# A change to a kernel

A Trainium2 kernel in Tile for eight cores. Each change is traced through the code before it is run; then its result is given, and at the end why.

## The inputs

From the reference program:

~~~python
kernel_name = 'mk_macaron_d1_jaxref_r4_ecf8da'
~~~

The reference program's inputs, by name, type and shape, before any split over the cores:

~~~text
L0_attn_x: bfloat16 [2, 1024, 512]
L0_attn_w_q: bfloat16 [512, 512]
L0_attn_w_k: bfloat16 [512, 512]
L0_attn_w_v: bfloat16 [512, 512]
L0_attn_w_o: bfloat16 [512, 512]
L0_ffn_weight: bfloat16 [512, 512]
L0_ffn_bias: bfloat16 [512]
L0_ffn_ln_gamma: bfloat16 [512]
L0_ffn_ln_beta: bfloat16 [512]
~~~

## The kernel

This version passes the check below.

~~~python
import numpy as np
import ml_dtypes
import concourse.bass as bass
import concourse.tile as tile
from concourse import mybir
from concourse.libnrt import ArmIdentity
from concourse.kernels.custom_comms.operand import get_peer_info
BF = mybir.dt.bfloat16
F32 = mybir.dt.float32
I16 = mybir.dt.int16
I32 = mybir.dt.int32
AF = mybir.ActivationFunctionType
AL = mybir.AluOpType
AX = mybir.AxisListType
ET = mybir.EngineType
SHIFT = 35.0
L_LO = 1e-25
L_HI = 1e33
SCALE = float(1.0 / np.sqrt(32.0))
def input_shard_spec():
    heads = (("core_b", "hbm"), None)
    return {
        "L0_attn_x": ("core_a", None, None),
        "L0_attn_w_q": heads,
        "L0_attn_w_k": heads,
        "L0_attn_w_v": heads,
    }
def _constants():
    ident = np.eye(128, dtype=np.float32)
    t = np.arange(1024, dtype=np.float32)
    inv = (1.0 / 10000.0 ** (np.arange(0, 32, 2, dtype=np.float32) / np.float32(32))).astype(np.float32)
    fr = np.outer(t, inv)
    emb = np.concatenate([fr, fr], -1)
    cos = np.tile(np.cos(emb).T, (4, 1))
    sin = np.tile(np.sin(emb).T, (4, 1))
    bf = ml_dtypes.bfloat16
    return (
        ident.astype(bf),
        np.concatenate([cos, sin], 1).astype(np.float32),
    )
_BY = {}
for _k in range(128):
    _a = ArmIdentity(_k, n=128)
    _BY[_a.logical] = _a
def _peer(arm, r):
    dst = _BY[arm.logical - arm.logical % 8 + r].pa
    return get_peer_info(arm.pa, dst)
def kernel(tc, ins, outs):
    nc = tc.nc
    ident_np, trig_np = _constants()
    cst_d = nc.inline_tensor(ident_np, name="cst_tab")
    trig_d = nc.inline_tensor(trig_np, name="trig_tab")
    x_d = ins["L0_attn_x"][0]
    out_d = outs[0]
    with (
        tc.sbuf_pool(name="cpool", bufs=1) as cp,
        tc.sbuf_pool(name="wpool", bufs=1) as wp,
        tc.sbuf_pool(name="stat", bufs=4) as sp,
        tc.sbuf_pool(name="work", bufs=3) as wk,
        tc.sbuf_pool(name="probs", bufs=4) as pb,
        tc.psum_pool(name="psum", bufs=2) as pp,
    ):
        gat = [cp.tile([128, 4, 4, 128], BF, name=f"gat{t}") for t in range(2)]
        PW = [128, 64, 64]
        crecv = [cp.tile([128, 4, PW[p]], BF, name=f"crecv{p}") for p in range(3)]
        yrecv = [cp.tile([PW[p], 8, 512], BF, name=f"yrecv{p}") for p in range(3)]
        pid = nc.sync.partition_id()
        with tc.collective(
            replica_groups=[list(range(8))],
            shared_outs=[b[:] for b in (*gat, *crecv, *yrecv)],
            sems=11,
        ) as cc:
            g_sem, c_sem, y_sem = cc.sems[0:2], cc.sems[2:5], (cc.sems[5:7], cc.sems[7:9], cc.sems[9:11])
            def group_send(jobs):
                total = set()
                for arm in tc.SwitchCoreId([ET.Pool], n=128):
                    me = arm.logical % 8
                    g = me // 4 * 4
                    for dst_of, src_of, sem, _ in jobs:
                        inc = 0
                        for d in (1, 2, 3, 0):
                            r = g + (me % 4 + d) % 4
                            info = _peer(arm, r)
                            cc.remote_dma(
                                dst_of(me % 4), src_of(r % 4), remote_sem=sem,
                                pid=info.peer_pid, routing_id=info.peer_routing_id,
                                dma_engine_mask=info.peer_dma_mask,
                            )
                            inc += bin(info.peer_dma_mask).count("1")
                        total.add(inc)
                assert len(total) == 1, total
                inc = total.pop()
                for k, (_, _, sem, bufs) in enumerate(jobs):
                    cc.wait_inc(sem, inc, acquire=bufs, expected_ns=2200)
            wf = wp.tile([128, 4, 512], BF, name="wf")
            wv_ = ins["L0_ffn_weight"].rearrange("(o p) f -> p o f", p=128)
            cst = cp.tile([128, 128], BF, name="cst")
            nc.scalar.dma_start(out=wf[:, 0:2, :], in_=wv_[:, 0:2, :])
            nc.scalar.dma_start(out=cst[:], in_=cst_d[:, :])
            nc.scalar.dma_start(out=wf[:, 2:4, :], in_=wv_[:, 2:4, :])
            gb = cp.tile([8, 128], BF, name="gb")
            nc.scalar.dma_start(out=gb[0:4, :], in_=ins["L0_ffn_ln_gamma"].rearrange("(a p) -> a p", p=128))
            nc.scalar.dma_start(out=gb[4:8, :], in_=ins["L0_ffn_ln_beta"].rearrange("(a p) -> a p", p=128))
            nc.scalar.preload_act_table_set("natural_log_exp_and_others")
            xs = cp.tile([128, 2, 512], BF, name="xs")
            j = pid % 4
            nc.sync.dma_start(out=xs[:, 0, :], in_=x_d[bass.ds(j * 128, 128), :])
            nc.sync.dma_start(out=xs[0:64, 1, :], in_=x_d[bass.ds(j * 64 + 512, 64), :])
            nc.sync.dma_start(out=xs[64:128, 1, :], in_=x_d[bass.ds(j * 64 + 768, 64), :])
            brow0 = cp.tile([1, 512], BF, name="brow0")
            nc.sync.dma_start(out=brow0[:], in_=ins["L0_ffn_bias"].rearrange("(a p) -> a p", a=1))
            wqkv = wp.tile([128, 3, 512], BF, name="wqkv")
            for i, n in enumerate(("L0_attn_w_k", "L0_attn_w_q", "L0_attn_w_v")):
                nc.sync.dma_start(out=wqkv[:, i, :], in_=ins[n][:, :])
            trig = cp.tile([128, 2, 1024], F32, name="trig")
            tv = trig_d[:, :].rearrange("p (a t) -> p a t", a=2)
            for c in range(2):
                nc.sync.dma_start(out=trig[:, :, 512 * c : 512 * c + 512], in_=tv[:, :, 512 * c : 512 * c + 512])
            wo = wp.tile([128, 4, 512], BF, name="wo")
            nc.sync.dma_start(out=wo[:], in_=ins["L0_attn_w_o"].rearrange("(o p) f -> p o f", p=128))
            ident = cst[:, 0:128]
            ones_f = cp.tile([128, 128], F32, name="ones_f")
            nc.vector.memset(ones_f[:], 1.0)
            ones_b = cp.tile([128, 128], BF, name="ones_b")
            nc.vector.memset(ones_b[:], 1.0)
            eps2 = cp.tile([128, 1], F32, name="eps2")
            nc.vector.memset(eps2[:], 1e-10)
            eps1 = cp.tile([128, 1], F32, name="eps1")
            nc.vector.memset(eps1[:], 1e-5)
            nshift = cp.tile([128, 1], F32, name="nshift")
            nc.vector.memset(nshift[:], -SHIFT)
            vaug = cp.tile([128, 8, 4, 33], BF, name="vaug")
            nc.gpsimd.memset(vaug[:, :, :, 32:33], 1.0)
            def ln_stats(src, scale, eps):
                n = src.shape[0]
                st = sp.tile([n, 6], F32, name="st", tag=f"st{n}")
                mv = sp.tile([n, 2], F32, name="mv", tag=f"mv{n}")
                nc.vector.bn_stats(st[:], src)
                nc.vector.bn_aggr(mv[:], st[:])
                lnv = sp.tile([n, 1], F32, name="lnv", tag=f"lnv{n}")
                rs = sp.tile([n, 1], F32, name="rs", tag=f"rs{n}")
                nc.scalar.activation(lnv[:], mv[:, 1:2], AF.Ln, bias=eps[0:n], scale=scale)
                nc.scalar.activation(rs[:], lnv[:], AF.Exp, scale=-0.5)
                return mv, rs
            def normed(src, mv, rs, tag):
                n = src.shape[0]
                xn = wk.tile([n, 512], BF, name="xn", tag=f"{tag}{n}", bufs=2)
                nc.vector.tensor_scalar(
                    out=xn[:], in0=src, scalar1=mv[:, 0:1], scalar2=rs[:], op0=AL.subtract, op1=AL.mult
                )
                return xn
            def transposed(xn, tag="m"):
                n = xn.shape[0]
                ps = pp.tile([128, 4, n], BF, name="t_ps", tag=tag)
                for ft in range(4):
                    nc.tensor.transpose(ps[:, ft, :], xn[:, ft * 128 : ft * 128 + 128], ident[0:n, 0:n])
                return ps
            asum = cp.tile([128, 3], F32, name="asum")
            junk = wk.tile([128, 1024], BF, name="junk", tag="junk", bufs=1)
            nc.scalar.activation(
                junk[:], wf[:, 0:2, :].rearrange("p a f -> p (a f)"), AF.Abs, accum_out=asum[:, 0:1]
            )
            nc.scalar.activation(junk[:, 0:512], wf[:, 2, :], AF.Abs, accum_out=asum[:, 1:2])
            nc.vector.tensor_reduce(
                out=asum[:, 2:3], in_=wf[:, 3, :], axis=AX.X, op=AL.add, apply_absolute_value=True
            )
            mv0, rs0 = ln_stats(xs[:, 0, :], 1.0 + 1e-5, eps2)
            wt_ps = [pp.tile([128, 2, 512], BF, name="wt_ps", tag="big") for _ in range(2)]
            for o in range(4):
                for ft in range(4):
                    nc.tensor.transpose(
                        wt_ps[ft // 2][:, ft % 2, o * 128 : o * 128 + 128],
                        wf[:, o, ft * 128 : ft * 128 + 128], ident,
                    )
            gb_ps = pp.tile([128, 8], BF, name="gb_ps", tag="m")
            nc.tensor.transpose(gb_ps[:], gb[:], cst[0:8, 0:8])
            gcol = cp.tile([128, 8], F32, name="gcol")
            nc.vector.tensor_scalar(out=gcol[:], in0=gb_ps[:], scalar1=0.5, scalar2=None, op0=AL.mult)
            tot = pp.tile([128, 512], F32, name="tot", tag="m")
            for o in range(3):
                nc.tensor.matmul(tot[:, 0:1], ones_f[:], asum[:, o : o + 1], start=(o == 0), stop=(o == 2))
            winv = cp.tile([128, 2], F32, name="winv")
            nc.vector.tensor_scalar(
                out=winv[:, 0:1], in0=tot[:, 0:1], scalar1=float(1.0 / (512 * 512)), scalar2=1e-5,
                op0=AL.mult, op1=AL.add,
            )
            nc.vector.reciprocal(winv[:, 1:2], winv[:, 0:1])
            wti = wp.tile([128, 4, 512], I16, name="wti")
            wt = wp.tile([128, 4, 512], BF, name="wt")
            wtg = wp.tile([128, 4, 512], BF, name="wtg")
            nc.scalar.activation(wti[:, 3, :], wt_ps[1][:, 1, :], AF.Copy, scale=winv[:, 1:2])
            for ft in range(3):
                nc.vector.tensor_scalar(
                    out=wti[:, ft, :], in0=wt_ps[ft // 2][:, ft % 2, :], scalar1=winv[:, 1:2], scalar2=None,
                    op0=AL.mult,
                )
            for ft in range(4):
                eng = nc.vector if ft < 2 else nc.gpsimd
                eng.tensor_scalar(
                    out=wt[:, ft, :], in0=wti[:, ft, :], scalar1=-1.0, scalar2=1.0, op0=AL.max, op1=AL.min
                )
            brow = cp.tile([1, 512], BF, name="brow")
            nc.vector.tensor_scalar(out=brow[:], in0=brow0[:], scalar1=0.5, scalar2=None, op0=AL.mult)
            x1 = cp.tile([128, 2, 512], BF, name="x1")
            xn2t = [cp.tile([128, 4, 128], BF, name=f"xn2t{t}") for t in range(2)]
            stats = [(mv0, rs0), None]
            for t in range(2):
                mv, rs = stats[t] or ln_stats(xs[:, t, :], 1.0 + 1e-5, eps2)
                xt_ps = transposed(normed(xs[:, t, :], mv, rs, "xn"))
                xt = wk.tile([128, 4, 128], BF, name="xt", tag="xt", bufs=2)
                for ft in range(4):
                    if ft % 2 == 0:
                        nc.scalar.activation(
                            xt[:, ft, :], xt_ps[:, ft, :], AF.Identity, scale=gcol[:, ft : ft + 1],
                            bias=gcol[:, 4 + ft : 5 + ft],
                        )
                    else:
                        nc.vector.tensor_scalar(
                            out=xt[:, ft, :], in0=xt_ps[:, ft, :], scalar1=gcol[:, ft : ft + 1],
                            scalar2=gcol[:, 4 + ft : 5 + ft], op0=AL.mult, op1=AL.add,
                        )
                y = pp.tile([128, 512], F32, name="y", tag="o")
                nc.tensor.matmul(y[:], ident, xs[:, t, :], start=True, stop=False)
                nc.tensor.matmul(y[:], ones_b[0:1, :], brow[:], start=False, stop=False)
                for ft in range(4):
                    nc.tensor.matmul(y[:], xt[:, ft, :], wt[:, ft, :], start=False, stop=(ft == 3))
                mv, rs = ln_stats(y[:], 1.0, eps1)
                xt2_ps = transposed(normed(y[:], mv, rs, "xn2"))
                nc.vector.tensor_copy(xn2t[t][:], xt2_ps[:])
                nc.scalar.copy(x1[:, t, :], y[:])
            wT = wp.tile([128, 3, 4, 128], BF, name="wT")
            wR = wp.tile([128, 2, 4, 128], BF, name="wR")
            for i in range(3):
                w_ps = transposed(wqkv[:, i, :])
                nc.scalar.copy(wT[:, i], w_ps[:])
                if i < 2:
                    src = wT[:, i].rearrange("p f (h a k) -> p (f h) a k", a=2, k=16)
                    dst = wR[:, i].rearrange("p f (h a k) -> p (f h) a k", a=2, k=16)
                    nc.gpsimd.tensor_scalar(
                        out=dst[:, :, 0, :], in0=src[:, :, 1, :], scalar1=-1.0, scalar2=None, op0=AL.mult
                    )
                    nc.gpsimd.tensor_copy(dst[:, :, 1, :], src[:, :, 0, :])
            group_send(
                [(lambda s, t=t: gat[t][:, s], lambda r, t=t: xn2t[t][:], g_sem[t], [gat[t][:]]) for t in range(2)]
            )
            qk = [cp.tile([128, 1024], BF, name="kT"), cp.tile([128, 1024], BF, name="qT")]
            kT, qT = qk
            def proj(which, c):
                ps = pp.tile([128, 2, 512], F32, name="pj", tag="big")
                tmp = wk.tile([128, 2, 512], F32, name="tmp", tag="tmp")
                for a, w in enumerate((wT, wR)):
                    for ft in range(4):
                        nc.tensor.matmul(
                            ps[:, a, :], w[:, which, ft, :], gat[c][:, :, ft, :], start=(ft == 0), stop=(ft == 3)
                        )
                    src, dst, tr = ps[:, a, :], tmp[:, a, :], trig[:, a, c * 512 : c * 512 + 512]
                    if c == 1:
                        src = src.rearrange("p (j h n) -> p h j n", j=4, h=2)
                        dst = dst.rearrange("p (h j n) -> p h j n", j=4, h=2)
                        tr = tr.rearrange("p (h j n) -> p h j n", j=4, h=2)
                    nc.vector.tensor_tensor(out=dst, in0=src, in1=tr, op=AL.mult)
                eng = nc.gpsimd if which == 0 else nc.vector
                eng.tensor_tensor(
                    out=qk[which][:, c * 512 : c * 512 + 512], in0=tmp[:, 0, :], in1=tmp[:, 1, :], op=AL.add
                )
            def vproj(c):
                ps = pp.tile([128, 4, 128], F32, name="vps", tag="m")
                for k in range(4):
                    for ft in range(4):
                        if c == 0:
                            nc.tensor.matmul(
                                ps[:, k, :], gat[0][:, k, ft, :], wT[:, 2, ft, :], start=(ft == 0), stop=(ft == 3)
                            )
                            continue
                        for b in range(2):
                            nc.tensor.matmul(
                                ps[64 * b : 64 * b + 64, k, :],
                                gat[1][:, 2 * (k % 2) + b, ft, 64 * (k // 2) : 64 * (k // 2) + 64],
                                wT[:, 2, ft, :], start=(ft == 0), stop=(ft == 3),
                            )
                nc.scalar.copy(
                    vaug[:, 4 * c : 4 * c + 4, :, 0:32], ps[:].rearrange("p k (h d) -> p k h d", h=4)
                )
            PIECES = [[(0, 1), (2, 3)], [(4, 5)], [(6, 7)]]
            ctxT = [cp.tile([128, 256 * len(g)], BF, name=f"ctxT{p}") for p, g in enumerate(PIECES)]
            o_tiles = {}
            def chunks(grp):
                kts = list(range(grp[1] + 1))
                out = []
                while kts:
                    n = 3 if len(kts) == 3 else 2
                    if len(kts) == 2 and grp[0] == 0:
                        n = 2
                    out.append(kts[:n])
                    kts = kts[n:]
                if len(out) > 1 and len(out[-1]) == 1:
                    out[-2:] = [out[-2] + out[-1]]
                return out
            def attn_units(grp, lo=0, hi=99):
                if grp not in o_tiles:
                    o_tiles[grp] = [pp.tile([128, 2, 4, 33], F32, name="o_ps", tag="o"), 0]
                o_ps = o_tiles[grp][0]
                total = 4 * sum(q + 1 for q in grp)
                units = [(kts, pair) for kts in chunks(grp) for pair in range(2)]
                for kts, pair in units[lo:hi]:
                    s_ps = pp.tile([128, 2, 512], F32, name="s_ps", tag="big")
                    segs = []
                    col = 0
                    for kt in kts:
                        qs = [q for q in grp if q >= kt]
                        n = 128 * len(qs)
                        for hh in range(2):
                            h = 2 * pair + hh
                            hp = slice(32 * h, 32 * h + 32)
                            nc.tensor.matmul(
                                s_ps[:, hh, col : col + n], kT[hp, kt * 128 : kt * 128 + 128],
                                qT[hp, qs[0] * 128 : qs[0] * 128 + n], start=True, stop=True,
                            )
                        for q in qs:
                            segs.append((kt, q, col))
                            col += 128
                    pt = pb.tile([128, 2, 512], BF, name="pt", tag="pt")
                    nc.scalar.activation(
                        pt[:, :, 0:col], s_ps[:, :, 0:col], AF.Exp, bias=nshift[:], scale=SCALE
                    )
                    for kt, q, c0 in segs:
                        if kt == q:
                            nc.gpsimd.memset(pt[64:128, :, c0 : c0 + 64], 0.0)
                    for kt, q, c0 in segs:
                        for hh in range(2):
                            h = 2 * pair + hh
                            k = o_tiles[grp][1]
                            nc.tensor.matmul(
                                o_ps[:, grp.index(q), h, :], pt[:, hh, c0 : c0 + 128], vaug[:, kt, h, :],
                                start=(k == 0), stop=(k == total - 1),
                            )
                            o_tiles[grp][1] += 1
            def to_ctx(cq, dst):
                n = cq.shape[1]
                c_ps = pp.tile([128, n, 128], BF, name="c_ps", tag="m")
                for i in range(n):
                    nc.tensor.transpose(c_ps[:, i, :], cq[:, i, :], ident)
                nc.vector.tensor_copy(dst.rearrange("p (n t) -> p n t", n=n), c_ps[:])
            def normalise(p):
                grps = PIECES[p]
                cnt = pp.tile([1, 8], F32, name="cnt", tag="m")
                for i, grp in enumerate(grps):
                    o_ps = o_tiles[grp][0]
                    ls = o_ps[:, :, :, 32:33]
                    lc = sp.tile([128, 2, 4, 1], F32, name="lc", tag="lc")
                    nc.vector.tensor_scalar(
                        out=lc[:], in0=ls, scalar1=L_HI, scalar2=L_LO, op0=AL.min, op1=AL.max
                    )
                    rl = sp.tile([128, 2, 4, 1], F32, name="rl", tag="rl")
                    nc.vector.reciprocal(rl[:], lc[:])
                    cq = wk.tile([128, 2, 4, 32], BF, name="cq", tag="cq")
                    nc.vector.tensor_tensor(
                        out=cq[:], in0=o_ps[:, :, :, 0:32], in1=rl[:].to_broadcast([128, 2, 4, 32]), op=AL.mult
                    )
                    eq = sp.tile([128, 2, 4, 1], BF, name="eq", tag="eq")
                    nc.vector.tensor_tensor(out=eq[:], in0=lc[:], in1=ls, op=AL.is_equal)
                    nc.tensor.matmul(
                        cnt[:], ones_b[:, 0:1], eq[:].rearrange("p a b c -> p (a b c)"),
                        start=(i == 0), stop=(i == len(grps) - 1),
                    )
                    to_ctx(cq[:].rearrange("p a h d -> p a (h d)"), ctxT[p][:, 256 * i : 256 * i + 256])
                tot8 = sp.tile([1, 1], F32, name="tot8", tag="tot8")
                nc.vector.tensor_reduce(out=tot8[:], in_=cnt[:], axis=AX.X, op=AL.add)
                flag = sp.tile([1, 1], I32, name="flag", tag="flag")
                nc.vector.tensor_scalar(
                    out=flag[:], in0=tot8[:], scalar1=float(1024 * len(grps)) - 0.5, scalar2=None, op0=AL.is_lt
                )
                return flag
            def exact(p):
                for i, q in enumerate(q for g in PIECES[p] for q in g):
                    cqs = wk.tile([128, 1, 128], BF, name="cqs", tag="cqs", bufs=2)
                    nk = 128 * (q + 1)
                    qc = slice(128 * q, 128 * q + 128)
                    for h in range(4):
                        hp = slice(32 * h, 32 * h + 32)
                        s2 = pp.tile([128, 1024], F32, name="s2", tag="big")
                        for k0 in range(0, nk, 512):
                            k1 = min(k0 + 512, nk)
                            nc.tensor.matmul(s2[:, k0:k1], qT[hp, qc], kT[hp, k0:k1], start=True, stop=True)
                        mx = sp.tile([128, 3], F32, name="mx", tag="mx", bufs=2)
                        nc.vector.memset(mx[:, 1:2], -3.0e38)
                        nc.vector.tensor_reduce(out=mx[:, 0:1], in_=s2[:, 0 : nk - 64], axis=AX.X, op=AL.max)
                        nc.vector.tensor_reduce(
                            out=mx[64:128, 1:2], in_=s2[64:128, nk - 64 : nk], axis=AX.X, op=AL.max
                        )
                        nc.vector.tensor_tensor(out=mx[:, 2:3], in0=mx[:, 0:1], in1=mx[:, 1:2], op=AL.max)
                        dg = wk.tile([128, 128], BF, name="dg", tag="dg", bufs=2)
                        nc.vector.tensor_scalar(
                            out=dg[:], in0=ident, scalar1=mx[:, 2:3], scalar2=-1.0, op0=AL.mult, op1=AL.mult
                        )
                        st = pp.tile([128, 1024], F32, name="sT", tag="big")
                        for kt in range(q + 1):
                            kc = slice(128 * kt, 128 * kt + 128)
                            nc.tensor.matmul(st[:, kc], kT[hp, kc], qT[hp, qc], start=True, stop=False)
                            nc.tensor.matmul(st[:, kc], ones_b[:], dg[:], start=False, stop=True)
                        pt = pb.tile([128, 1024], BF, name="ptx", tag="pt")
                        nc.scalar.activation(pt[:, 0:nk], st[:, 0:nk], AF.Exp, scale=SCALE)
                        nc.gpsimd.memset(pt[64:128, nk - 128 : nk - 64], 0.0)
                        o2 = pp.tile([128, 33], F32, name="o2", tag="m")
                        for kt in range(q + 1):
                            nc.tensor.matmul(
                                o2[:], pt[:, 128 * kt : 128 * kt + 128], vaug[:, kt, h, :],
                                start=(kt == 0), stop=(kt == q),
                            )
                        r2 = sp.tile([128, 1], F32, name="r2", tag="r2", bufs=2)
                        nc.vector.reciprocal(r2[:], o2[:, 32:33])
                        nc.vector.tensor_scalar(
                            out=cqs[:, 0, hp], in0=o2[:, 0:32], scalar1=r2[:], scalar2=None, op0=AL.mult
                        )
                    to_ctx(cqs[:], ctxT[p][:, 128 * i : 128 * i + 128])
            def guard_and_send(p, flag):
                v = nc.values_load(flag[:], engines=[ET.PE, ET.Activation, ET.DVE, ET.Pool])
                with tc.If(v > 0):
                    exact(p)
                w = PW[p]
                group_send(
                    [(lambda s: crecv[p][:, s, :], lambda r: ctxT[p][:, r * w : r * w + w], c_sem[p], [crecv[p][:]])]
                )
            woT = wp.tile([128, 4, 512], BF, name="woT")
            brow2 = cp.tile([1, 2, 512], BF, name="brow2")
            def prep_tail():
                for half in range(2):
                    w_ps = pp.tile([128, 2, 512], BF, name="wo_ps", tag="m")
                    for o in range(4):
                        for f in range(2):
                            ft = 2 * half + f
                            nc.tensor.transpose(
                                w_ps[:, f, o * 128 : o * 128 + 128], wo[:, o, ft * 128 : ft * 128 + 128], ident
                            )
                    nc.vector.tensor_copy(woT[:, 2 * half : 2 * half + 2, :], w_ps[:])
                bcol = cp.tile([128, 4], BF, name="bcol")
                nc.vector.tensor_copy(bcol[:], gcol[:, 4:8])
                b_ps = pp.tile([1, 512], F32, name="b_ps", tag="m")
                nc.tensor.matmul(b_ps[:], ones_b[0:1, 0:1], brow[:], start=True, stop=False)
                for ft in range(4):
                    nc.tensor.matmul(b_ps[:], bcol[:, ft : ft + 1], wt[:, ft, :], start=False, stop=(ft == 3))
                nc.vector.tensor_copy(brow2[:, 0, :], b_ps[:])
                nc.vector.tensor_tensor(out=brow2[:, 1, :], in0=b_ps[:], in1=brow2[:, 0, :], op=AL.subtract)
                for ft in range(4):
                    nc.gpsimd.tensor_scalar(
                        out=wtg[:, ft, :], in0=wt[:, ft, :], scalar1=gcol[:, ft : ft + 1], scalar2=None, op0=AL.mult
                    )
            def tail(p):
                n = PW[p]
                sel = ident if p == 0 else cst[:, 64 * (p - 1) : 64 * p]
                o = pp.tile([n, 512], F32, name="op", tag="m")
                nc.tensor.matmul(o[:], sel, x1[:, min(p, 1), :], start=True, stop=False)
                for s in range(4):
                    nc.tensor.matmul(o[:], crecv[p][:, s, :], woT[:, s, :], start=False, stop=(s == 3))
                x2 = wk.tile([n, 512], BF, name="x2", tag=f"x2{n}", bufs=2)
                mv, rs = ln_stats(o[:], 1.0 + 1e-5, eps2)
                nc.scalar.copy(x2[:], o[:])
                xt_ps = transposed(normed(o[:], mv, rs, "xn"))
                xt = wk.tile([128, 4, n], BF, name="xt", tag=f"xt{n}", bufs=2)
                nc.vector.tensor_copy(xt[:], xt_ps[:])
                y = pp.tile([n, 512], F32, name="y2", tag="m")
                nc.tensor.matmul(y[:], ident[0:n, 0:n], x2[:], start=True, stop=False)
                for k in range(2):
                    nc.tensor.matmul(y[:], ones_b[0:1, 0:n], brow2[:, k, :], start=False, stop=False)
                for ft in range(4):
                    nc.tensor.matmul(y[:], xt[:, ft, :], wtg[:, ft, :], start=False, stop=(ft == 3))
                yo = wk.tile([n, 512], BF, name="yo", tag=f"yo{n}", bufs=2)
                nc.vector.tensor_copy(yo[:], y[:])
                return yo
            def final(p, yo):
                w = PW[p]
                t0 = (0, 512, 768)[p]
                for arm in tc.SwitchCoreId([ET.Pool, ET.SP], n=128):
                    me = arm.logical % 8
                    info = _peer(arm, 0)
                    cc.remote_dma(
                        yrecv[p][:, me, :], yo[:], remote_sem=y_sem[p][me // 4], pid=info.peer_pid,
                        routing_id=info.peer_routing_id, dma_engine_mask=info.peer_dma_mask,
                    )
                    if me == 0:
                        for b in range(2):
                            inc = sum(
                                bin(_peer(_BY[arm.logical + 4 * b + r], 0).peer_dma_mask).count("1")
                                for r in range(4)
                            )
                            got = yrecv[p][:, 4 * b : 4 * b + 4, :]
                            cc.wait_inc(y_sem[p][b], inc, acquire=[got])
                            nc.sync.dma_start(
                                out=out_d[b, t0 : t0 + 4 * w, :].rearrange("(j p) f -> p j f", p=w), in_=got
                            )
            proj(0, 0)
            proj(1, 0)
            vproj(0)
            attn_units((0, 1))
            attn_units((2, 3))
            proj(0, 1)
            proj(1, 1)
            vproj(1)
            fA = normalise(0)
            attn_units((4, 5), 0, 2)
            prep_tail()
            guard_and_send(0, fA)
            attn_units((4, 5), 2)
            fB = normalise(1)
            attn_units((6, 7), 0, 2)
            guard_and_send(1, fB)
            yA = tail(0)
            attn_units((6, 7), 2, 5)
            final(0, yA)
            attn_units((6, 7), 5)
            fC = normalise(2)
            yB = tail(1)
            guard_and_send(2, fC)
            final(1, yB)
            yC = tail(2)
            final(2, yC)
~~~

## The check

Each version is built for the chip and then run in the instruction-level simulator with its race detector on. The run must end, and the outputs must be finite and agree with the reference within bounds. A version can fail by a data race, a semaphore race, a deadlock, NaN or inf, wrong values, a read of memory that it has not written, or a refusal by the build. The simulator fills memory that was never written with NaN and refuses most reads of bytes that still belong to an earlier tile. Tile gives a tile its slot at its first write; tiles of one tag take their slots in the order in which the code first writes them, while other ready work may be reordered; a deadlock over slots is found when the kernel is built.

## Change 1, to the kernel above

~~~diff
--- before.py
+++ after.py
@@ -64,15 +64,19 @@
         PW = [128, 64, 64]
         crecv = [cp.tile([128, 4, PW[p]], BF, name=f"crecv{p}") for p in range(3)]
         yrecv = [cp.tile([PW[p], 8, 512], BF, name=f"yrecv{p}") for p in range(3)]
+        frecv = cp.tile([1, 8, 16], F32, name="frecv")
+        crecv_x = cp.tile([128, 4, 256], BF, name="crecv_x")
+        yrecv_x = cp.tile([128, 8, 2, 512], BF, name="yrecv_x")
         pid = nc.sync.partition_id()
         with tc.collective(
             replica_groups=[list(range(8))],
-            shared_outs=[b[:] for b in (*gat, *crecv, *yrecv)],
-            sems=11,
+            shared_outs=[b[:] for b in (*gat, *crecv, *yrecv, frecv, crecv_x, yrecv_x)],
+            sems=15,
         ) as cc:
             g_sem, c_sem, y_sem = cc.sems[0:2], cc.sems[2:5], (cc.sems[5:7], cc.sems[7:9], cc.sems[9:11])
-            def group_send(jobs):
-                total = set()
+            f_sem, cx_sem, yx_sem = cc.sems[11], cc.sems[12], cc.sems[13:15]
+            def group_send(jobs, with_flag=False):
+                total, ftotal = set(), set()
                 for arm in tc.SwitchCoreId([ET.Pool], n=128):
                     me = arm.logical % 8
                     g = me // 4 * 4
@@ -88,25 +92,38 @@
                             )
                             inc += bin(info.peer_dma_mask).count("1")
                         total.add(inc)
+                    if with_flag:
+                        finc = 0
+                        for r in range(8):
+                            info = _peer(arm, r)
+                            cc.remote_dma(
+                                frecv[:, me, :], flag[:], remote_sem=f_sem, pid=info.peer_pid,
+                                routing_id=info.peer_routing_id, dma_engine_mask=info.peer_dma_mask,
+                            )
+                            finc += bin(_peer(_BY[arm.logical - me + r], me).peer_dma_mask).count("1")
+                        ftotal.add(finc)
                 assert len(total) == 1, total
                 inc = total.pop()
                 for k, (_, _, sem, bufs) in enumerate(jobs):
                     cc.wait_inc(sem, inc, acquire=bufs, expected_ns=2200)
+                if with_flag:
+                    assert len(ftotal) == 1, ftotal
+                    cc.wait_inc(f_sem, ftotal.pop(), acquire=[frecv[:]], expected_ns=2200)
             wf = wp.tile([128, 4, 512], BF, name="wf")
             wv_ = ins["L0_ffn_weight"].rearrange("(o p) f -> p o f", p=128)
             cst = cp.tile([128, 128], BF, name="cst")
             nc.scalar.dma_start(out=wf[:, 0:2, :], in_=wv_[:, 0:2, :])
             nc.scalar.dma_start(out=cst[:], in_=cst_d[:, :])
             nc.scalar.dma_start(out=wf[:, 2:4, :], in_=wv_[:, 2:4, :])
-            gb = cp.tile([8, 128], BF, name="gb")
-            nc.scalar.dma_start(out=gb[0:4, :], in_=ins["L0_ffn_ln_gamma"].rearrange("(a p) -> a p", p=128))
-            nc.scalar.dma_start(out=gb[4:8, :], in_=ins["L0_ffn_ln_beta"].rearrange("(a p) -> a p", p=128))
             nc.scalar.preload_act_table_set("natural_log_exp_and_others")
             xs = cp.tile([128, 2, 512], BF, name="xs")
             j = pid % 4
             nc.sync.dma_start(out=xs[:, 0, :], in_=x_d[bass.ds(j * 128, 128), :])
             nc.sync.dma_start(out=xs[0:64, 1, :], in_=x_d[bass.ds(j * 64 + 512, 64), :])
             nc.sync.dma_start(out=xs[64:128, 1, :], in_=x_d[bass.ds(j * 64 + 768, 64), :])
+            gb = cp.tile([8, 128], BF, name="gb")
+            nc.sync.dma_start(out=gb[0:4, :], in_=ins["L0_ffn_ln_gamma"].rearrange("(a p) -> a p", p=128))
+            nc.sync.dma_start(out=gb[4:8, :], in_=ins["L0_ffn_ln_beta"].rearrange("(a p) -> a p", p=128))
             brow0 = cp.tile([1, 512], BF, name="brow0")
             nc.sync.dma_start(out=brow0[:], in_=ins["L0_ffn_bias"].rearrange("(a p) -> a p", a=1))
             wqkv = wp.tile([128, 3, 512], BF, name="wqkv")
@@ -129,6 +146,10 @@
             nc.vector.memset(eps1[:], 1e-5)
             nshift = cp.tile([128, 1], F32, name="nshift")
             nc.vector.memset(nshift[:], -SHIFT)
+            mrow = cp.tile([1, 2, 128], BF, name="mrow")
+            nc.gpsimd.memset(mrow[:], 0.0)
+            nc.gpsimd.memset(mrow[:, 0, 64:128], 1.0)
+            nc.gpsimd.memset(mrow[:, 1, 0:64], -1.0e30)
             vaug = cp.tile([128, 8, 4, 33], BF, name="vaug")
             nc.gpsimd.memset(vaug[:, :, :, 32:33], 1.0)
             def ln_stats(src, scale, eps):
@@ -188,15 +209,15 @@
             wti = wp.tile([128, 4, 512], I16, name="wti")
             wt = wp.tile([128, 4, 512], BF, name="wt")
             wtg = wp.tile([128, 4, 512], BF, name="wtg")
-            nc.scalar.activation(wti[:, 3, :], wt_ps[1][:, 1, :], AF.Copy, scale=winv[:, 1:2])
-            for ft in range(3):
+            for ft in range(2, 4):
+                nc.scalar.activation(wti[:, ft, :], wt_ps[1][:, ft % 2, :], AF.Copy, scale=winv[:, 1:2])
+            for ft in range(2):
                 nc.vector.tensor_scalar(
                     out=wti[:, ft, :], in0=wt_ps[ft // 2][:, ft % 2, :], scalar1=winv[:, 1:2], scalar2=None,
                     op0=AL.mult,
                 )
             for ft in range(4):
-                eng = nc.vector if ft < 2 else nc.gpsimd
-                eng.tensor_scalar(
+                nc.vector.tensor_scalar(
                     out=wt[:, ft, :], in0=wti[:, ft, :], scalar1=-1.0, scalar2=1.0, op0=AL.max, op1=AL.min
                 )
             brow = cp.tile([1, 512], BF, name="brow")
@@ -209,16 +230,10 @@
                 xt_ps = transposed(normed(xs[:, t, :], mv, rs, "xn"))
                 xt = wk.tile([128, 4, 128], BF, name="xt", tag="xt", bufs=2)
                 for ft in range(4):
-                    if ft % 2 == 0:
-                        nc.scalar.activation(
-                            xt[:, ft, :], xt_ps[:, ft, :], AF.Identity, scale=gcol[:, ft : ft + 1],
-                            bias=gcol[:, 4 + ft : 5 + ft],
-                        )
-                    else:
-                        nc.vector.tensor_scalar(
-                            out=xt[:, ft, :], in0=xt_ps[:, ft, :], scalar1=gcol[:, ft : ft + 1],
-                            scalar2=gcol[:, 4 + ft : 5 + ft], op0=AL.mult, op1=AL.add,
-                        )
+                    nc.vector.tensor_scalar(
+                        out=xt[:, ft, :], in0=xt_ps[:, ft, :], scalar1=gcol[:, ft : ft + 1],
+                        scalar2=gcol[:, 4 + ft : 5 + ft], op0=AL.mult, op1=AL.add,
+                    )
                 y = pp.tile([128, 512], F32, name="y", tag="o")
                 nc.tensor.matmul(y[:], ident, xs[:, t, :], start=True, stop=False)
                 nc.tensor.matmul(y[:], ones_b[0:1, :], brow[:], start=False, stop=False)
@@ -236,7 +251,7 @@
                 if i < 2:
                     src = wT[:, i].rearrange("p f (h a k) -> p (f h) a k", a=2, k=16)
                     dst = wR[:, i].rearrange("p f (h a k) -> p (f h) a k", a=2, k=16)
-                    nc.gpsimd.tensor_scalar(
+                    nc.vector.tensor_scalar(
                         out=dst[:, :, 0, :], in0=src[:, :, 1, :], scalar1=-1.0, scalar2=None, op0=AL.mult
                     )
                     nc.gpsimd.tensor_copy(dst[:, :, 1, :], src[:, :, 0, :])
@@ -246,14 +261,18 @@
             qk = [cp.tile([128, 1024], BF, name="kT"), cp.tile([128, 1024], BF, name="qT")]
             kT, qT = qk
             def proj(which, c):
-                ps = pp.tile([128, 2, 512], F32, name="pj", tag="big")
+                if c == 0:
+                    pj = pp.tile([128, 2, 512], F32, name="pj", tag="big")
+                    planes = [pj[:, 0, :], pj[:, 1, :]]
+                else:
+                    planes = [pp.tile([128, 512], F32, name="pj1", tag="m")[:] for _ in range(2)]
                 tmp = wk.tile([128, 2, 512], F32, name="tmp", tag="tmp")
                 for a, w in enumerate((wT, wR)):
                     for ft in range(4):
                         nc.tensor.matmul(
-                            ps[:, a, :], w[:, which, ft, :], gat[c][:, :, ft, :], start=(ft == 0), stop=(ft == 3)
+                            planes[a], w[:, which, ft, :], gat[c][:, :, ft, :], start=(ft == 0), stop=(ft == 3)
                         )
-                    src, dst, tr = ps[:, a, :], tmp[:, a, :], trig[:, a, c * 512 : c * 512 + 512]
+                    src, dst, tr = planes[a], tmp[:, a, :], trig[:, a, c * 512 : c * 512 + 512]
                     if c == 1:
                         src = src.rearrange("p (j h n) -> p h j n", j=4, h=2)
                         dst = dst.rearrange("p (h j n) -> p h j n", j=4, h=2)
@@ -312,10 +331,20 @@
                         for hh in range(2):
                             h = 2 * pair + hh
                             hp = slice(32 * h, 32 * h + 32)
-                            nc.tensor.matmul(
-                                s_ps[:, hh, col : col + n], kT[hp, kt * 128 : kt * 128 + 128],
-                                qT[hp, qs[0] * 128 : qs[0] * 128 + n], start=True, stop=True,
-                            )
+                            kc = kT[hp, kt * 128 : kt * 128 + 128]
+                            c0, q0 = col, qs[0] * 128
+                            if kt in grp:
+                                nc.tensor.matmul(
+                                    s_ps[:, hh, col : col + 128], mrow[:, 0, :], mrow[:, 1, :], start=True, stop=False
+                                )
+                                nc.tensor.matmul(
+                                    s_ps[:, hh, col : col + 128], kc, qT[hp, q0 : q0 + 128], start=False, stop=True
+                                )
+                                c0, q0 = c0 + 128, q0 + 128
+                            if c0 < col + n:
+                                nc.tensor.matmul(
+                                    s_ps[:, hh, c0 : col + n], kc, qT[hp, q0 : (qs[-1] + 1) * 128], start=True, stop=True
+                                )
                         for q in qs:
                             segs.append((kt, q, col))
                             col += 128
@@ -323,9 +352,6 @@
                     nc.scalar.activation(
                         pt[:, :, 0:col], s_ps[:, :, 0:col], AF.Exp, bias=nshift[:], scale=SCALE
                     )
-                    for kt, q, c0 in segs:
-                        if kt == q:
-                            nc.gpsimd.memset(pt[64:128, :, c0 : c0 + 64], 0.0)
                     for kt, q, c0 in segs:
                         for hh in range(2):
                             h = 2 * pair + hh
@@ -335,12 +361,17 @@
                                 start=(k == 0), stop=(k == total - 1),
                             )
                             o_tiles[grp][1] += 1
-            def to_ctx(cq, dst):
+            def to_ctx(cq, dst, split=1):
                 n = cq.shape[1]
                 c_ps = pp.tile([128, n, 128], BF, name="c_ps", tag="m")
                 for i in range(n):
                     nc.tensor.transpose(c_ps[:, i, :], cq[:, i, :], ident)
-                nc.vector.tensor_copy(dst.rearrange("p (n t) -> p n t", n=n), c_ps[:])
+                if split == 2:
+                    nc.vector.tensor_copy(dst, c_ps[:, 0, :].rearrange("p (a t) -> p a t", a=2))
+                else:
+                    nc.vector.tensor_copy(dst.rearrange("p (n t) -> p n t", n=n), c_ps[:])
+            sums = cp.tile([1, 4], F32, name="sums")
+            flag = cp.tile([1, 16], F32, name="flag")
             def normalise(p):
                 grps = PIECES[p]
                 cnt = pp.tile([1, 8], F32, name="cnt", tag="m")
@@ -364,15 +395,10 @@
                         start=(i == 0), stop=(i == len(grps) - 1),
                     )
                     to_ctx(cq[:].rearrange("p a h d -> p a (h d)"), ctxT[p][:, 256 * i : 256 * i + 256])
-                tot8 = sp.tile([1, 1], F32, name="tot8", tag="tot8")
-                nc.vector.tensor_reduce(out=tot8[:], in_=cnt[:], axis=AX.X, op=AL.add)
-                flag = sp.tile([1, 1], I32, name="flag", tag="flag")
-                nc.vector.tensor_scalar(
-                    out=flag[:], in0=tot8[:], scalar1=float(1024 * len(grps)) - 0.5, scalar2=None, op0=AL.is_lt
-                )
-                return flag
-            def exact(p):
-                for i, q in enumerate(q for g in PIECES[p] for q in g):
+                nc.vector.tensor_reduce(out=sums[:, p : p + 1], in_=cnt[:], axis=AX.X, op=AL.add)
+            def exact():
+                ctx_x = cp.tile([128, 4, 256], BF, name="ctx_x")
+                for q in range(8):
                     cqs = wk.tile([128, 1, 128], BF, name="cqs", tag="cqs", bufs=2)
                     nk = 128 * (q + 1)
                     qc = slice(128 * q, 128 * q + 128)
@@ -396,11 +422,12 @@
                         st = pp.tile([128, 1024], F32, name="sT", tag="big")
                         for kt in range(q + 1):
                             kc = slice(128 * kt, 128 * kt + 128)
-                            nc.tensor.matmul(st[:, kc], kT[hp, kc], qT[hp, qc], start=True, stop=False)
+                            if kt == q:
+                                nc.tensor.matmul(st[:, kc], mrow[:, 0, :], mrow[:, 1, :], start=True, stop=False)
+                            nc.tensor.matmul(st[:, kc], kT[hp, kc], qT[hp, qc], start=kt != q, stop=False)
                             nc.tensor.matmul(st[:, kc], ones_b[:], dg[:], start=False, stop=True)
                         pt = pb.tile([128, 1024], BF, name="ptx", tag="pt")
                         nc.scalar.activation(pt[:, 0:nk], st[:, 0:nk], AF.Exp, scale=SCALE)
-                        nc.gpsimd.memset(pt[64:128, nk - 128 : nk - 64], 0.0)
                         o2 = pp.tile([128, 33], F32, name="o2", tag="m")
                         for kt in range(q + 1):
                             nc.tensor.matmul(
@@ -412,15 +439,15 @@
                         nc.vector.tensor_scalar(
                             out=cqs[:, 0, hp], in0=o2[:, 0:32], scalar1=r2[:], scalar2=None, op0=AL.mult
                         )
-                    to_ctx(cqs[:], ctxT[p][:, 128 * i : 128 * i + 128])
-            def guard_and_send(p, flag):
-                v = nc.values_load(flag[:], engines=[ET.PE, ET.Activation, ET.DVE, ET.Pool])
-                with tc.If(v > 0):
-                    exact(p)
+                    if q < 4:
+                        to_ctx(cqs[:], ctx_x[:, q, 0:128])
+                    else:
+                        r, col = 2 * (q % 2), 128 + 64 * (q // 2 - 2)
+                        to_ctx(cqs[:], ctx_x[:, r : r + 2, col : col + 64], split=2)
+                return ctx_x
+            def piece_job(p):
                 w = PW[p]
-                group_send(
-                    [(lambda s: crecv[p][:, s, :], lambda r: ctxT[p][:, r * w : r * w + w], c_sem[p], [crecv[p][:]])]
-                )
+                return (lambda s: crecv[p][:, s, :], lambda r: ctxT[p][:, r * w : r * w + w], c_sem[p], [crecv[p][:]])
             woT = wp.tile([128, 4, 512], BF, name="woT")
             brow2 = cp.tile([1, 2, 512], BF, name="brow2")
             def prep_tail():
@@ -445,17 +472,16 @@
                     nc.gpsimd.tensor_scalar(
                         out=wtg[:, ft, :], in0=wt[:, ft, :], scalar1=gcol[:, ft : ft + 1], scalar2=None, op0=AL.mult
                     )
-            def tail(p):
-                n = PW[p]
-                sel = ident if p == 0 else cst[:, 64 * (p - 1) : 64 * p]
+            def tail(cr, sel, t):
+                n = cr.shape[2]
                 o = pp.tile([n, 512], F32, name="op", tag="m")
-                nc.tensor.matmul(o[:], sel, x1[:, min(p, 1), :], start=True, stop=False)
+                nc.tensor.matmul(o[:], sel, x1[:, t, :], start=True, stop=False)
                 for s in range(4):
-                    nc.tensor.matmul(o[:], crecv[p][:, s, :], woT[:, s, :], start=False, stop=(s == 3))
+                    nc.tensor.matmul(o[:], cr[:, s, :], woT[:, s, :], start=False, stop=(s == 3))
                 x2 = wk.tile([n, 512], BF, name="x2", tag=f"x2{n}", bufs=2)
                 mv, rs = ln_stats(o[:], 1.0 + 1e-5, eps2)
-                nc.scalar.copy(x2[:], o[:])
-                xt_ps = transposed(normed(o[:], mv, rs, "xn"))
+                nc.vector.tensor_copy(x2[:], o[:])
+                xt_ps = transposed(normed(x2[:], mv, rs, "xn"))
                 xt = wk.tile([128, 4, n], BF, name="xt", tag=f"xt{n}", bufs=2)
                 nc.vector.tensor_copy(xt[:], xt_ps[:])
                 y = pp.tile([n, 512], F32, name="y2", tag="m")
@@ -467,6 +493,8 @@
                 yo = wk.tile([n, 512], BF, name="yo", tag=f"yo{n}", bufs=2)
                 nc.vector.tensor_copy(yo[:], y[:])
                 return yo
+            def tail_of(p):
+                return tail(crecv[p], ident if p == 0 else cst[:, 64 * (p - 1) : 64 * p], min(p, 1))
             def final(p, yo):
                 w = PW[p]
                 t0 = (0, 512, 768)[p]
@@ -496,21 +524,60 @@
             proj(0, 1)
             proj(1, 1)
             vproj(1)
-            fA = normalise(0)
+            normalise(0)
             attn_units((4, 5), 0, 2)
             prep_tail()
-            guard_and_send(0, fA)
+            group_send([piece_job(0)])
             attn_units((4, 5), 2)
-            fB = normalise(1)
+            normalise(1)
             attn_units((6, 7), 0, 2)
-            guard_and_send(1, fB)
-            yA = tail(0)
+            group_send([piece_job(1)])
             attn_units((6, 7), 2, 5)
+            yA = tail_of(0)
             final(0, yA)
             attn_units((6, 7), 5)
-            fC = normalise(2)
-            yB = tail(1)
-            guard_and_send(2, fC)
+            normalise(2)
+            yB = tail_of(1)
+            bad = sp.tile([1, 1], F32, name="bad")
+            nc.vector.tensor_reduce(out=bad[:], in_=sums[:, 0:3], axis=AX.X, op=AL.add)
+            nc.vector.tensor_scalar(
+                out=flag[:], in0=bad[:].to_broadcast([1, 16]), scalar1=4095.5, scalar2=None, op0=AL.is_lt
+            )
+            group_send([piece_job(2)], with_flag=True)
             final(1, yB)
-            yC = tail(2)
+            yC = tail_of(2)
+            anybad = sp.tile([1, 1], F32, name="anybad")
+            nc.vector.tensor_reduce(
+                out=anybad[:], in_=frecv[:].rearrange("p a b -> p (a b)"), axis=AX.X, op=AL.add
+            )
+            flag_i = sp.tile([1, 1], I32, name="flag_i")
+            nc.vector.tensor_copy(flag_i[:], anybad[:])
             final(2, yC)
+            v = nc.values_load(flag_i[:])
+            with tc.If(v > 0):
+                ctx_x = exact()
+                group_send([(lambda s: crecv_x[:, s, :], lambda r: ctx_x[:, r, :], cx_sem, [crecv_x[:]])])
+                y_x = cp.tile([128, 2, 512], BF, name="y_x")
+                for t in range(2):
+                    yt = tail(crecv_x[:, :, 128 * t : 128 * t + 128], ident, t)
+                    nc.vector.tensor_copy(y_x[:, t, :], yt[:])
+                for arm in tc.SwitchCoreId([ET.Pool, ET.SP], n=128):
+                    me = arm.logical % 8
+                    info = _peer(arm, 0)
+                    cc.remote_dma(
+                        yrecv_x[:, me], y_x[:], remote_sem=yx_sem[me // 4], pid=info.peer_pid,
+                        routing_id=info.peer_routing_id, dma_engine_mask=info.peer_dma_mask,
+                    )
+                    if me == 0:
+                        for b in range(2):
+                            inc = sum(
+                                bin(_peer(_BY[arm.logical + 4 * b + r], 0).peer_dma_mask).count("1")
+                                for r in range(4)
+                            )
+                            got = yrecv_x[:, 4 * b : 4 * b + 4]
+                            cc.wait_inc(yx_sem[b], inc, acquire=[got])
+                            for t0, w, rows, t in ((0, 128, 0, 0), (512, 64, 0, 1), (768, 64, 64, 1)):
+                                nc.sync.dma_start(
+                                    out=out_d[b, t0 : t0 + 4 * w, :].rearrange("(j p) f -> p j f", p=w),
+                                    in_=got[rows : rows + w, :, t, :],
+                                )
~~~

### Trace

1. Hunks in diff order.
 - New tiles: `frecv` [1,8,16] F32, `crecv_x` [128,4,256] BF, `yrecv_x` [128,8,2,512] BF. Semaphores go from 11 to 15.
 - `group_send` gains a flag broadcast to all eight cores.
 - The `gb` loads move to the sync queue.
 - New `mrow` [1,2,128] BF.
 - Engine moves for `wti`, `wt`, `xt` and `wR`.
 - `proj(.,1)` takes two `pj1` tiles of tag "m".
 - `attn_units` masks by a K=1 matmul in place of the Pool memset on `pt`.
 - `to_ctx` gains a split form; `sums` and `flag` replace the per-piece flags.
 - `exact` covers all q and uses `mrow`.
 - `tail` takes its receive buffer as an argument and normalises `x2`.
 - The main order changes, with one guarded redo at the end.

2. Space. The larger additions per partition are 16384 (`yrecv_x`), 2048 each for `crecv_x`, `ctx_x` and `y_x`, and 512 each for `frecv` and `mrow`: about 23.5 KB. The tiles in `cp` come to roughly 86 KB, those in `wp` to 32 KB, and the work and probs pools to some 40 KB. That is far below 208 KiB.

3. Semaphores. `cc.sems[11]`, `[12]` and `[13:15]` are disjoint from 0..10, and index 14 is the last of 15. For f_sem, core `me` is written once by each of eight senders r, and `finc` sums the mask of r towards `me`, so it counts arrivals and not sends. Each sender writes its own row `frecv[:, me, :]`, 64 bytes. One wait, one use: no foreign increment can meet it.

4. Name `flag`. `group_send` reads it as a free name. It is bound by `flag = cp.tile([1, 16], F32...)` before the only call with `with_flag=True`, and its bytes are written by the `is_lt` instruction just before. Sums: piece 0 counts 2 x 1024, pieces 1 and 2 count 1024 each, 4096 in all; the threshold 4095.5 fits. Only `sums[:, 0:3]` is read, and three calls of `normalise` write it.

5. PSUM slots. "big" is 2 x 2 banks, "m" is 2 x 1 and "o" is 2 x 1: eight. `pj1` is 512 F32, exactly one bank. In `proj(0,1)` plane 0 is written, then plane 1; each is released by its multiply into `tmp`. The next "m" tile waits only for those multiplies, which need nothing later. No cycle.

6. Engine moves. ScalarE reads `wt_ps[1]` for ft 2 and 3, VectorE reads `wt_ps[0]`: separate banks. `wR` halves are written by VectorE and Pool from SBUF with disjoint columns. `gb` is fully written by two DMAs before its transpose, under Tile's dependencies.

7. Mask values. `mrow[:, 0, 64:128]` is 1 and `mrow[:, 1, 0:64]` is -1e30, so the product is -1e30 for keys 64..127 against queries 0..63, the block that the removed memset zeroed. Exp of SCALE times that is 0, finite. When `kt in grp`, `qs[0] == kt`, so the masked columns start at `col`. Group (0,1), kt=0: n=256, mask on 0..127, then `c0=128`, one plain matmul on 128..255 against q=1. kt=1: `col`=256, mask on 256..383, then `c0 = 384 = col + n`, no third matmul. Group (6,7), kt=7 is alike. Values and columns agree.

8. Accumulation bits. The mask matmul has start=True, clearing the bank's bits and setting its own columns; the score matmul with start=False adds there. Earlier columns in the bank are finished groups, and cleared bits do not alter data. In order, the sums are right.

9. Are those two matmuls kept apart in the array? The mask's operands are `mrow`, one partition at partition 0, so it lies in row group 0. The score's operands are `kT[hp, ...]` with `hp = slice(32 * h, 32 * h + 32)`. For pair 0: hh=0 gives h=0, row group 0, the same rows. hh=1 gives h=1, partitions 32..63, a disjoint row group, and both write `s_ps[:, 1, col : col + 128]`, one bank and all four quadrants. For pair 1, h=2 and h=3 sit at 64 and 96, disjoint as well.

10. What orders them? Both are on TensorE, so only queue order. The Trainium skill's PSUM page says that different row tiles cannot access the same PSUM bank at the same time and that software must synchronise them; such writes were measured to raise the collision error. The TensorE page has tiles in different row groups running concurrently with starts about 4 ns apart, and completion in program order does not keep the writes from overlapping. Tile's bank tracking leaves two TensorE instructions to queue order, and its remedy is a separate PSUM tile per row tile.

11. Could an existing wait cover it? Neither matmul waits for the other through another engine; `mrow`, `kT` and `qT` are all written earlier, and the reader is the Exp afterwards. Before the change each bank of `s_ps` had a single head: hh=0 only h=0 or 2, hh=1 only h=1 or 3, so one row tile per bank. The old `ones_b`/`dg` pair in `exact` uses all 128 rows, overlapping every row group. The K=1 bias matmuls share rows 0 with their neighbours of K=64 or 128. The new pair is the first with disjoint rows in one bank. One doubt: whether K=1 is laid out as a 32-row tile or over the full array is not printed.

12. Remaining places. The plain matmul of the next columns uses the same `hp` as the score. `exact` has the same mask pair, on a guarded path. `to_ctx` with split=2 for q=4 writes `ctx_x[:, 0:2, 128:192]`, for q=7 `ctx_x[:, 2:4, 192:256]`: [128,2,64] on both sides. In the redo, `got[rows : rows + w, :, t, :]` is [w,4,512] against the output's shape. How the builder treats a collective wait inside `tc.If` is not printed.

13. Weighing. Space, semaphores, slots, values and names close. The open fault is the mask matmul in row group 0 and the score matmul in row group 1, 2 or 3, writing one bank with queue order alone. It arises in the first `attn_units((0, 1))`, on the unconditional path, ahead of anything in the redo. The expected result is a PSUM bank conflict reported as a data race, with the tile size of the K=1 matmul as the remaining uncertainty.

Verdict before the run: it fails with a data race (chance of passing: 37 in 100).

### Result

The version failed with a data race.

~~~text
concourse.bass_interp.WorkerRaceCondition: Worker process crashed during simulation: 5 (exit code 1), 7 (exit code 1), 8 (exit code 1)
Worker 5 raised bass_rust.PsumBankConflict: PSUM bank conflict (core 4): PE WRITE(s_ps_1411) and the earlier PE WRITE(s_ps_1411) both use PSUM bank 1, partitions 0-31, and nothing orders them: the earlier instruction is PE instruction #195 and engine PE is only synchronized with PE instructions through #149. PSUM collision: two Tensor Engine matmuls from different row tiles (stationary operands at SBUF partitions 0 and 32, tiling mode 32x128) write the same PSUM bank quadrant (partitions 0-127 and 0-127) without ordering. The PE array runs different row tiles of one tiling mode concurrently; o [cut]
Prior Instruction I-1415 :  PE Matmult out=[dt.float32@s_ps_1411_set+512:[[1024, 128], [1, 128]]] in=[dt.bfloat16@mrow_162_set+128:[[256, 1], [1, 128]], dt.bfloat16@mrow_162_set:[[256, 1], [1, 128]]] start_tensor_calc=True stop_tensor_calc=False tile_size=(32, 128) tile_position=(0, 0) ldweights=False  layer=timed_kernel
Current Instruction I-1416 :  PE Matmult out=[dt.float32@s_ps_1411_set+512:[[1024, 128], [1, 128]]] in=[dt.bfloat16@qT_1358_set+32768:[[1024, 32], [1, 128]], dt.bfloat16@kT_1357_set+32768:[[1024, 32], [1, 128]]] start_tensor_calc=False stop_tensor_calc=True tile_size=(32, 128) tile_position=(32, 0) ldweights=False  layer=timed_kernel
Prior Instruction Traceback:
File "kernel.py", line 522, in kernel
attn_units((0, 1))
File "kernel.py", line 337, in attn_units
nc.tensor.matmul(
~~~

## Trying a fix

Steps 9 and 10 found this: I-1415 reads `mrow` at tile_position (0, 0), I-1416 reads `kT` at (32, 0), both 32x128 into bank 1. The printed size settles step 11's doubt. Each mask matmul, also in `exact`, needs its head's row tile.

~~~diff
--- before.py
+++ after.py
@@ -147,5 +147,5 @@
             nshift = cp.tile([128, 1], F32, name="nshift")
             nc.vector.memset(nshift[:], -SHIFT)
-            mrow = cp.tile([1, 2, 128], BF, name="mrow")
+            mrow = cp.tile([128, 2, 128], BF, name="mrow")
             nc.gpsimd.memset(mrow[:], 0.0)
             nc.gpsimd.memset(mrow[:, 0, 64:128], 1.0)
@@ -336,5 +336,6 @@
                             if kt in grp:
                                 nc.tensor.matmul(
-                                    s_ps[:, hh, col : col + 128], mrow[:, 0, :], mrow[:, 1, :], start=True, stop=False
+                                    s_ps[:, hh, col : col + 128], mrow[32 * h : 32 * h + 1, 0, :],
+                                    mrow[32 * h : 32 * h + 1, 1, :], start=True, stop=False
                                 )
                                 nc.tensor.matmul(
@@ -424,5 +425,8 @@
                             kc = slice(128 * kt, 128 * kt + 128)
                             if kt == q:
-                                nc.tensor.matmul(st[:, kc], mrow[:, 0, :], mrow[:, 1, :], start=True, stop=False)
+                                nc.tensor.matmul(
+                                    st[:, kc], mrow[32 * h : 32 * h + 1, 0, :], mrow[32 * h : 32 * h + 1, 1, :],
+                                    start=True, stop=False,
+                                )
                             nc.tensor.matmul(st[:, kc], kT[hp, kc], qT[hp, qc], start=kt != q, stop=False)
                             nc.tensor.matmul(st[:, kc], ones_b[:], dg[:], start=False, stop=True)
~~~

The mask now reads one partition at 32 * h, the first row of `hp`, so mask and score share a row tile and queue order suffices. K stays 1, so the product stays -1e30. The three memsets fill all 128 partitions, and the bytes per partition stay 512. What remains is a fault that the first one hid, most likely in the flag exchange or in the collective work inside `tc.If`, which the failed run never reached. Chance of passing: 77 in 100.

The patched version passed the check.

The pass confirms that sharing the head's row tile clears the conflict. It cures the fault: queue order suffices within one row tile, and neither a wait nor a loosened check was added. The K=1 mask and the rest of the change stay. The `exact` hunk mends the same slip but was not tested alone, and no output shows whether the guarded redo ran; the patched version was not run on a chip.

## Why change 1 failed

The Trainium skill's PSUM page gives the rule: different row tiles may not write one bank × quadrant at the same time, and software must order them. Before the change a Pool memset on `pt` did the masking, so each bank of `s_ps` held one head's row tile. The fault is real on the chip too: such writes were measured to raise the collision error at four or more fp32 columns, and here there are 128.

The trace in hindsight. Steps 9 and 10 decided the case. Step 11's doubt about how K=1 is laid out is settled by the printed tile size. Step 12's doubt about a collective wait inside `tc.If` was left to unprinted behaviour; such a wait executes nothing by default, and the patched version keeps those lines and builds. Whether any run entered the guarded redo is not shown.

To carry over. When a matmul that uses fewer than 128 rows is added, in an accumulation group or not, compare its row tile with those of the other matmuls that write the same PSUM bank and quadrant: TensorE starts and completes matmuls in queue order, but that does not keep the writes of different row tiles from overlapping. Where they are different row tiles of one tiling mode, put them in one row tile, write to different banks, or order them.
